# A change to a kernel

A Trainium2 kernel in raw Bass. Each change is traced through the code before it is run; then its result is given, and at the end why.

## The inputs

From the reference program:

~~~python
kernel_name = 'mk_prb_d1_jaxref_r4_b4ee80'
~~~

The reference program's inputs, by name, type and shape:

~~~text
L0_attn_x: float32 [2, 2048, 256]
L0_attn_Wq: float32 [256, 256]
L0_attn_Wk: float32 [256, 256]
L0_attn_Wv: float32 [256, 256]
L0_attn_Wo: float32 [256, 256]
L0_attn_bo: float32 [256]
L0_ffn_router_w: float32 [8, 256]
L0_ffn_expert_w1: float32 [8, 1024, 256]
L0_ffn_expert_w2: float32 [8, 256, 1024]
~~~

## The kernel

This version passes the check below. Parts that the changes do not touch are left out, as marked.

~~~python
from contextlib import ExitStack
import concourse.bass as bass
from concourse import mybir
ALU = mybir.AluOpType
ACT = mybir.ActivationFunctionType
F32 = mybir.dt.float32
F16 = mybir.dt.float16
I32 = mybir.dt.int32
AX = mybir.AxisListType.X
P = 128
B, SEQ, D = 2, 2048, 256
TOK = B * SEQ
NT = TOK // P
NW = SEQ // P
HEADS, LH, DH = 16, 4, 16
GD = (HEADS - LH) * DH
LD = LH * DH
KC = D // P
E, F, TOPK = 8, 1024, 2
FC = F // P
G = 2 * P
NG = (TOK * TOPK + E * (G - 1)) // G
NB = G // P * NG
PAD = P
BIG = 3.0e38
XS, WS, HS, AS = 256.0, 64.0, 16.0, 64.0
QS = 16.0
UN_XW, UN_AW, UN_HW = 1 / (XS * WS), 1 / (AS * WS), 1 / (HS * WS)
# ... lines 29 to 36 stand in the diff
        def sb(name, shape, dt=F32):
            return ctx.enter_context(nc.sbuf_tensor(name, shape, dt))
        def sem(name):
            return ctx.enter_context(nc.semaphore(name))
        def pair(name, shape, dt=F32):
            return [sb(f"{name}{b}", shape, dt) for b in range(2)]
        xn_rows = nc.dram_tensor("xn_rows", (TOK + PAD, D), F32).ap()
        w1h, w1l = sb("w1h", [P, E * KC * F], F16), sb("w1l", [P, E * KC * F], F16)
        w2h, w2l = sb("w2h", [P, E * FC * D], F16), sb("w2l", [P, E * FC * D], F16)
# ... lines 46 to 52 stand in the diff
        bias = sb("bias", [P, D])
        minus_half = sb("minus_half", [P, 1])
        scores = sb("scores", [P, NT, E])
        xin, xn, xb = pair("xin", [P, D]), pair("xn", [P, D]), pair("xb", [P, D])
        stats, mv = pair("stats", [P, 6]), pair("mv", [P, 2])
        veps, rstd = pair("veps", [P, 1]), pair("rstd", [P, 1])
        xth, xtl = pair("xth", [P, D], F16), pair("xtl", [P, D], F16)
        low_row = sb("low_row", [P, LH + 1])
        qm, qt, kt = pair("qm", [P, P], F16), pair("qt", [P, P], F16), pair("kt", [P, 2, 2 * P], F16)
        val = [pair(f"val{b}_", [P, VC]) for b in range(2)]
        qmax, qsum, qrec = pair("qmax", [P, 12]), pair("qsum", [P, 12]), pair("qrec", [P, 12])
# ... lines 64 to 77 stand in the diff
            for m in shape:
                n *= m
            flat = t[:].rearrange("p a b -> p (a b)") if len(t.shape) == 3 else (
                t[:].rearrange("p a b c -> p (a b c)") if len(t.shape) == 4 else t[:])
            if dt is F16:
                ap = flat[:, off:off + n // 2].bitcast(F16)
            else:
                ap = flat[:, off:off + n]
                if dt is not F32:
                    ap = ap.bitcast(dt)
            names = "abcd"[:len(shape)]
            if len(shape) == 1:
                return ap
            return ap.rearrange(f"p ({' '.join(names)}) -> p {' '.join(names)}",
                                **{c: m for c, m in zip(names[:-1], shape[:-1])})
        small = spare[1]
        c0 = 0
        sm = {}
        for name, shape, dt in (("m1", (NT,), F32), ("m2", (NT,), F32), ("pm", (NT,), F32), ("ed", (NT,), F32),
                                ("dn", (NT,), F32), ("val", (NT, TOPK, 2), F32), ("rk", (NT, TOPK), F32),
                                ("ri", (NT, TOPK), I32), ("rp", (NT, TOPK), I32),
                                ("pos", (NT * TOPK,), F32), ("blk", (NT * TOPK,), F32), ("order", (E,), F32),
                                ("one", (NT,), F32), ("pcol", (1,), F32), ("tok", (NT,), F32), ("jiota", (NG,), F32)):
            n = 1
            for m in shape:
                n *= m
            sm[name] = view(small, c0, *shape, dt=dt)
# ... lines 105 to 115 stand in the diff
        x_loaded = [sem(f"x_loaded{b}") for b in range(2)]
        xn_stored = [sem(f"xn_stored{b}") for b in range(2)]
# ... lines 118 to 131 stand in the diff
                    jobs.append((lambda n, k=k, m=m, c=c: wqk[n][:, k, m, :, c, :],
                                 wsrc[name][:, k, 0:LD].rearrange("p (h e) -> p h e", e=DH)))
        with nc.Block() as block:
            @block.sync
# ... lines 136 to 143 stand in the diff
                    sp.dma_start(stage[m][:], w[0:P, :]).then_inc(w_loaded[m], 16)
                sp.wait_ge(zeroed, 1)
                sp.dma_start(xn_rows[TOK:TOK + PAD, :], zero_rows).then_inc(padded, 16)
                sp.dma_start(out[TOK:TOK + PAD, :], zero_rows).then_inc(padded, 16)
                sp.wait_ge(got_c, 16)
                sp.wait_ge(padded, 32)
            @block.gpsimd
            def _(pool):
                pool.memset(ident[:], 0.0).then_inc(pool_const, 1)
                pool.memset(causal[:, 0:2 * P], 0.0).then_inc(pool_const, 1)
                pool.memset(causal[:, 2 * P:3 * P], BIG).then_inc(pool_const, 1)
# ... lines 155 to 167 stand in the diff
                        pool.affine_select(out=v, in_=v, compare_op=ALU.is_ge, fill=0.0, base=base,
                                           pattern=[[sign, width // DH], [0, DH]],
                                           channel_multiplier=mult).then_inc(pool_const, 1)
                        step += 1
                for base, mult, sign in ((-DH, 1, -32), (31, -1, 32)):
                    pool.wait_ge(pool_const, step)
                    pool.affine_select(out=low_row[:, 0:LH], in_=low_row[:, 0:LH], compare_op=ALU.is_ge, fill=0.0,
                                       base=base, pattern=[[sign, LH]], channel_multiplier=mult).then_inc(pool_const, 1)
                    step += 1
                pool.memset(sm["one"], 1.0)
                for name, pattern, base, mult in (("order", [-1, E], E, 0), ("jiota", [1, NG], 0, 0),
                                                  ("pcol", [0, 1], 0, 1), ("tok", [P, NT], -TOK, 1)):
                    ins = pool.iota(sm[name], pattern=[pattern], base=base, channel_multiplier=mult,
                                    allow_small_or_imprecise_dtypes=True)
                ins.then_inc(pool_const, 1)
                pool.wait_ge(s["veps_in"], 1)
# ... lines 184 to 201 stand in the diff
                dve.wait_ge(s["stats_in"], 1)
                dve.bn_aggr(mv[0][:], stats[0][:]).then_inc(s["aggregated"], 1)
                dve.wait_ge(s["aggregated"], 1)
                dve.tensor_scalar(veps[0][:], mv[0][:, 1:2], 1e-5, None, ALU.add).then_inc(s["veps_in"], 1)
                dve.wait_ge(s["rstd_in"], 1)
                dve.tensor_scalar(xn[0][:], xin[0][:], mv[0][:, 0:1], rstd[0][:], ALU.subtract,
                                  ALU.mult).then_inc(s["xn_in"], 1)
                for c, (dst, src) in enumerate(jobs):
# ... lines 210 to 217 stand in the diff
        def stepper(eng, name, first):
            value = eng.alloc_register(name)
            eng.reg_mov(value, first)
            def wait(semaphore, written_out=None):
                if written_out is not None:
                    eng.wait_ge(semaphore, written_out)
                else:
                    eng.wait_ge(semaphore, value)
                    eng.reg_add(value, value, 1)
            return wait
        class Step:
            def __init__(self, eng, i, b, u=None):
                self.eng, self.i, self.b, self.u = eng, i, b, i % 2 if u is None else u
            def has(self, off):
                return not isinstance(self.i, int) or 0 <= 2 * self.i + self.b + off < NT
            def last(self, n):
                return isinstance(self.i, int) and 2 * self.i + self.b == NT + n
            def row(self, off):
                return (self.b + off) % 2
            def window(self, off):
                return self.i + (self.b + off) // 2
            def odd(self, off):
                return (self.u + (self.b + off) // 2) % 2
            def own(self, off):
                return slice(self.odd(off) * P, (self.odd(off) + 1) * P)
            def first_row(self, off):
                return (self.row(off) * NW + self.window(off)) * P
            def wait(self, semaphore, off):
                c = self.b + off + 1
                if isinstance(self.i, int):
                    if 2 * self.i + c > 0:
                        self.eng.wait_ge(semaphore, 2 * self.i + c)
                else:
                    self.eng.wait_ge(semaphore, 2 * self.i + c)
# ... lines 252 to 267 left out
        def three(pe, dst, lhs, rhs, chunks):
            terms = [(k, a, c) for k in chunks for a, c in ((0, 0), (0, 1), (1, 0))]
            for n, (k, a, c) in enumerate(terms):
                ins = pe.matmul(dst, lhs(a, k), rhs(c, k), start=(n == 0), stop=(n == len(terms) - 1))
            return ins
        b_xnt, b_tok0, b_tok1, b_s, b_ctx, b_att, b_out = bank[0], bank[1], bank[2], bank[3:5], bank[5], bank[6], bank[7]
        TE = NT * E
        eq, oh1, oh2, rest = (view(ss, c * TE, NT, E) for c in range(4))
        rank, prod = view(spare[0], 0, NT, E), view(spare[0], TE, NT, E)
# ... lines 277 to 293 left out
        routed, rconst = sem("routed"), sem("rconst")
        gate_exp, counted, mapped = sem("gate_exp"), sem("counted"), sem("mapped")
        both_in, val_in, hot_in = sem("both_in"), sem("val_in"), sem("hot_in")
        vals_in, vals2_in, hot_used = sem("vals_in"), sem("vals2_in"), sem("hot_used")
        zeros_in = sem("zeros_in")
        def route_constants(pool):
            pool.wait_ge(s["att_ps"], NT)
# ... lines 301 to 307 left out
            pool.affine_select(out=tri, in_=tri, compare_op=ALU.is_gt, fill=0.0, base=0,
                               pattern=[[1, P]], channel_multiplier=-1).then_inc(rconst, 1)
        def route_values(pool):
            val = sm["val"].rearrange("p t c v -> p (t c) v")
            pool.wait_ge(val_in, 1)
            with pool.Fori(0, NT * TOPK // CH // MB) as i:
                for m in range(MB):
# ... lines 315 to 317 left out
                    pool.tensor_tensor(blk_vals[m][:, 0, :, :], onehot_blk[m][:, 0:1, :].to_broadcast([P, 2, NB]),
                                       val[:, col, :].rearrange("p c v -> p (c v)").unsqueeze(2)
                                       .to_broadcast([P, 2, NB]), ALU.mult).then_inc(vals_in, 1)
        def route_act(act):
            act.wait_ge(gate_exp, 1)
            act.activation(sm["ed"], sm["dn"], ACT.Exp).then_inc(gate_exp, 1)
            val = sm["val"].rearrange("p t c v -> p (t c) v")
            act.wait_ge(val_in, 1)
            with act.Fori(0, NT * TOPK // CH // MB) as i:
                for m in range(MB):
# ... lines 328 to 330 left out
                    for v in range(2):
                        ins = act.activation(blk_vals[m][:, 1, v, :], onehot_blk[m][:, 1, :], ACT.Copy,
                                             scale=val[:, col, v])
                    ins.then_inc(vals2_in, 1)
# ... lines 335 to 341 left out
        def route_tables(pe):
            pe.wait_ge(zeros_in, 1)
            pe.matmul(bank[2][:, 0:2 * NB], zeros[:, 0:P], zeros, start=True, stop=False, skip_group_check=True)
            with pe.Fori(0, NT * TOPK // CH // MB) as i:
                for m in range(MB):
                    pe.wait_ge(vals_in, MB * i + m + 1)
                    pe.wait_ge(vals2_in, MB * i + m + 1)
                    for c in range(CH):
                        ins = pe.matmul(bank[2][:, 0:2 * NB], onehot_pos[m][:, c, :],
# ... lines 351 to 364 left out
        def route_top2(dve):
# ... lines 366 to 376 left out
            dve.tensor_tensor(both, oh1, oh2, ALU.add).then_inc(both_in, 1)
            dve.tensor_tensor(sm["dn"], sm["m2"], sm["m1"], ALU.subtract).then_inc(gate_exp, 1)
        def route_slots(dve):
            dve.wait_ge(s["att_ps"], NT)
# ... lines 381 to 386 left out
            dve.tensor_copy(sm["val"][:, :, :, 0], sm["tok"].unsqueeze(2).to_broadcast([P, NT, TOPK])).then_inc(val_in, 1)
# ... lines 388 to 411 left out
        def route_onehots(dve):
            with dve.Fori(0, NT * TOPK // CH // MB) as i:
                for m in range(MB):
# ... lines 415 to 418 left out
                    dve.tensor_tensor(onehot_pos[m], pos_iota.unsqueeze(1).to_broadcast([P, CH, P]),
                                      sm["pos"][:, cols].unsqueeze(2).to_broadcast([P, CH, P]),
# ... lines 421 to 424 left out
            then(dve, dve.tensor_tensor(cmp, incb.unsqueeze(1).to_broadcast([P, NG, E]),
                                   sm["jiota"].unsqueeze(2).to_broadcast([P, NG, E]), ALU.is_le))
            then(dve, dve.tensor_reduce(ta[:, 0:NG], cmp, AX, ALU.add))
# ... lines 428 to 431 left out
            then(dve, dve.tensor_scalar(tb, table[:, 0, :], 0.0, sm["pcol"], ALU.is_equal, ALU.mult))
            then(dve, dve.scalar_tensor_tensor(out=slot_row, in0=table[:, 0, :], scalar=float(TOK), in1=tb,
                                          op0=ALU.add, op1=ALU.add))
        with nc.Block() as block:
            @block.sync
            def _(sp):
                def load_x(t, off):
                    sp.dma_start(xin[t.row(off)][:], x[DS(t.first_row(off), P), :]).then_inc(x_loaded[t.row(off)], 16)
                def load_weights(t, off):
                    m, w = t.row(off), (w1c, w2c)[t.row(off)]
                    sp.dma_start(stage[m][:], w[DS(t.window(off) * P, P), :]).then_inc(w_loaded[m], 16)
                def store_xn(t, off):
                    b = t.row(off)
                    t.wait(s["xn_in"], off)
                    sp.dma_start(xn_rows[DS(t.first_row(off), P), :], xn[b][:]).then_inc(xn_stored[b], 16)
                def step(t):
                    if t.has(-3):
                        b = t.row(-3)
                        t.wait(s["res_in"], -3)
                        sp.dma_start(out[DS(t.first_row(-3), P), :], res[b][:]).then_inc(res_stored[b], 16)
                    if t.has(-2):
                        b = t.row(-2)
                        t.wait(s["res_in"], -4)
                        sp.dma_start(xb[b][:], x[DS(t.first_row(-2), P), :]).then_inc(xb_loaded[b], 16)
# ... lines 456 to 462 left out
                first = Step(sp, 0, 0)
                store_xn(first, 0)
                load_x(first, 2)
                steps(sp, step)
                for b in range(2):
                    sp.wait_ge(xn_stored[b], 16 * NW)
                    sp.wait_ge(res_stored[b], 16 * NW)
            @block.gpsimd
            def _(pool):
                wait_hi = tile_stepper(pool, "hi_value", 0)
                def step(t):
                    if t.has(-1):
                        b = t.row(-1)
                        t.wait(s["kexp_in"], -1)
                        pool.tensor_tensor(ke[b][:, 0:GD], ke[b][:, 0:GD], krelu[b][:], ALU.add).then_inc(s["ke_in"], 1)
                    if t.has(1):
# ... lines 479 to 484 stand in the diff
                        if t.last(1):
                            route_constants(pool)
                        t.wait_dma(xb_loaded, -2)
                        pool.tensor_tensor(xb[b][:], xb[b][:], bias[:], ALU.add).then_inc(s["xb_in"], 1)
                    if t.has(0):
# ... lines 490 to 492 left out
                        pool.tensor_scalar(stage[m][:], stage[m][:], WS, 1.0, ALU.mult, ALU.mult).then_inc(s["stage_up"], 1)
                        t.wait(s["stage_up"], 0)
                        pool.tensor_tensor(lo[:, DS(t.window(0) * F, F)], stage[m][:], hi[:, DS(t.window(0) * F, F)],
                                           ALU.subtract).then_inc(s["stage_lo"], 1)
# ... lines 497 to 500 left out
                steps(pool, step)
                route_values(pool)
            @block.scalar
            def _(act):
                def step(t):
                    if t.has(0):
                        b = t.row(0)
                        t.wait(s["xnt"], 0)
                        t.wait(s["tok1"], -2)
                        act.activation(xth[b][:], b_xnt[:, 0:D], ACT.Copy, scale=XS).then_inc(s["xth_in"], 1)
                        hi = (w1h, w2h)[b]
# ... lines 512 to 522 stand in the diff
                            t.wait(s[f"negmax{half}"], -1)
                            t.wait(s["rrec_in"], -3)
                            for h in range(2 * half, 2 * half + 2):
                                ins = act.activation(ss[:, h, :], ss[:, h, :], ACT.Exp, scale=-1.0,
                                                     bias=negmax[b][:, h:h + 1], accum_out=rsum[b][:, h:h + 1])
# ... lines 528 to 536 stand in the diff
                        t.wait(s["qt_in"], -2)
                        act.activation(qm[b][:], b_xnt[:, D:D + P], ACT.Copy,
                                       scale=low_row[:, LH:LH + 1]).then_inc(s["qm_in"], 1)
                        t.wait(s["head3"], -2)
                        act.activation(kt[b][:, 0, t.own(0)], b_xnt[:, D + P:D + 2 * P], ACT.Copy,
                                       scale=QS * UN_XW).then_inc(s["kh_in"], 1)
                        t.wait(s["qsub_in"], 0)
                        act.activation(qs[b][:, 0:GD], qs[b][:, 0:GD], ACT.Exp, scale=UN_XW).then_inc(s["qexp_in"], 1)
                    if t.has(-1):
                        t.wait(s["pt_ps"], -1)
                        t.wait(s["att_ps"], -2)
                        act.activation(pt[:, 2:4, :, :], b_s[1][:].rearrange("p (h c n) -> p h c n", h=2, c=2),
                                       ACT.Copy).then_inc(s["ptb_in"], 1)
                    if t.has(0):
                        b = t.row(0)
                        t.wait(s["ctx_ps"], -2)
                        act.activation(ke[b][:, 0:GD], b_tok0[:, CK:CK + GD], ACT.Relu, scale=-UN_XW)\
                            .then_inc(s["kneg_in"], 1)
                        t.wait(s["ke_in"], -2)
                        act.activation(krelu[b][:], b_tok0[:, CK:CK + GD], ACT.Relu, scale=UN_XW)
                        act.activation(scores[:, DS(b * NW + t.window(0), 1), :], b_tok0[:, CR:CR + E], ACT.Copy,
                                       scale=UN_XW).then_inc(s["tok0_read"], 1)
                        t.wait(s["kneg_in"], 0)
                        act.activation(ke[b][:, 0:GD], ke[b][:, 0:GD], ACT.Exp, scale=-1.0).then_inc(s["kexp_in"], 1)
# ... lines 561 to 580 stand in the diff
                        t.wait(s["kt_in"], -1)
                        for k in range(KC):
                            ins = pe.transpose(b_xnt[:, k * P:(k + 1) * P], xn[b][:, k * P:(k + 1) * P], ident[:])
                        ins.then_inc(s["xnt"], 1)
                    if t.has(-1):
                        t.wait(s["kt_in"], -1)
# ... lines 587 to 615 stand in the diff
                        t.wait(s["qgt_in"], -2)
                        for g in range(2):
                            ins = pe.transpose(b_ctx[:, g * P:(g + 1) * P], qs[b][:, g * P:(g + 1) * P], ident[:])
                        ins.then_inc(s["qgt_ps"], 1)
                        t.wait(s["ke_in"], -1)
                        t.wait(s["v_in"], -1)
# ... lines 622 to 639 stand in the diff
                        t.wait(s["tok0_read"], -1)
                        xt = (xth[b], xtl[b])
                        lhs = lambda a, k: xt[a][:, k * P:(k + 1) * P]
                        three(pe, b_tok0[:, 0:CV], lhs, lambda c, k: wtok[c][:, k, 0:CV],
                              range(KC)).then_inc(s["tok0"], 1)
                        for m in range(2):
                            ins = three(pe, b_xnt[:, D + m * P:D + (m + 1) * P],
                                        lambda a, k: wqk[a][:, k, m, :, :, :].rearrange("p h c e -> p (h c e)"),
                                        lambda c, k: xt[c][:, k * P:(k + 1) * P], range(KC))
                        ins.then_inc(s["qk"], 1)
                    if t.has(-1):
                        for half in range(2):
                            t.wait(s[f"prob{half}"], -1)
                            for h in range(2 * half, 2 * half + 2):
                                for c in range(2):
                                    c0 = (h % 2) * 2 * P + c * P
                                    ins = pe.transpose(b_s[half][:, c0:c0 + P], ss[:, h, c * P:(c + 1) * P], ident[:])
                        ins.then_inc(s["pt_ps"], 1)
                    if t.has(0):
                        t.wait(s["v_in"], -1)
                        t.wait(s["new_in"], -1)
                        three(pe, b_tok1[:, 0:D], lhs, lambda c, k: wtok[c][:, k, CV:NTOKC],
                              range(KC)).then_inc(s["tok1"], 1)
                def step_or_route(t):
                    step(t)
# ... lines 665 to 669 left out
            def _(dve):
                def spread(ap, n):
                    return ap.unsqueeze(len(ap.shape)).to_broadcast([*ap.shape, n])
                def heads(ap):
                    return ap.rearrange("p (h e) -> p h e", e=DH)
# ... lines 675 to 680 left out
                def variance_of(t, off):
# ... lines 682 to 685 left out
                    dve.tensor_scalar(veps[b][:], mv[b][:, 1:2], 1e-5, None, ALU.add).then_inc(s["veps_in"], 1)
                def normed(t, off):
# ... lines 688 to 691 left out
                    dve.tensor_scalar(xn[b][:], xin[b][:], mv[b][:, 0:1], rstd[b][:], ALU.subtract,
                                      ALU.mult).then_inc(s["xn_in"], 1)
                def masked(t, half):
                    wait_scores[half](s[f"head{2 * half + 1}"], t)
                    mask = causal[:, 0:2 * P] if t.odd(-1) else causal[:, P:3 * P]
                    for h in (2 * half, 2 * half + 1):
                        c0 = (h % 2) * 2 * P
                        ins = dve.tensor_tensor_reduce(ss[:, h, :], b_s[half][:, c0:c0 + 2 * P], mask,
                                                       DH ** -0.5 / QS ** 2, BIG, ALU.add, ALU.min,
                                                       negmax[t.row(-1)][:, h:h + 1])
                    ins.then_inc(s[f"negmax{half}"], 1)
                def step(t):
                    if t.has(-3):
                        b = t.row(-3)
                        t.wait(s["pr_ps"], -3)
                        t.wait(s["xb_in"], -3)
# ... lines 708 to 713 stand in the diff
                        dve.scalar_tensor_tensor(out=xtl[b][:], in0=b_xnt[:, 0:D], scalar=XS, in1=xth[b][:],
                                                 op0=ALU.mult, op1=ALU.subtract).then_inc(s["xtl_in"], 1)
                    if t.has(1):
                        mean_of(t, 1)
                    if t.has(1):
                        variance_of(t, 1)
                    if t.has(-1):
                        t.wait(s["pt_ps"], -2)
# ... lines 722 to 735 stand in the diff
                        t.wait(s["ctx_ps"], -1)
# ... lines 737 to 754 stand in the diff
                    if t.has(-1):
                        b = t.row(-1)
                        t.wait(s["den_in"], -1)
                        dve.reciprocal(rden[b][:], den[b][:]).then_inc(s["rden_in"], 1)
                    if t.has(0):
                        b = t.row(0)
                        t.wait(s["tok0"], 0)
                        dve.tensor_reduce(qmax[b][:], heads(b_tok0[:, CQ:CQ + GD]), AX, ALU.max).then_inc(s["qmax_in"], 1)
                    if t.has(-1):
                        b = t.row(-1)
                        t.wait(s["rden_in"], -1)
                        dve.tensor_tensor(qgt[b][:].rearrange("p g (u n) -> p g u n", u=2),
                                          b_ctx[:, 0:D].rearrange("p (g u n) -> p g u n", g=2, u=2),
                                          spread(rden[b][:], P // 2), ALU.mult).then_inc(s["qgt_in"], 1)
                    if t.has(0):
# ... lines 770 to 772 left out
                        dve.tensor_tensor(heads(qs[b][:, 0:GD]), heads(b_tok0[:, CQ:CQ + GD]), spread(qmax[b][:], DH),
                                          ALU.subtract).then_inc(s["qsub_in"], 1)
# ... lines 775 to 778 left out
                    if t.has(0):
# ... lines 780 to 782 left out
                        dve.scalar_tensor_tensor(out=qt[b][:], in0=b_xnt[:, D:D + P], scalar=-QS * UN_XW, in1=qm[b][:],
                                                 op0=ALU.mult, op1=ALU.subtract).then_inc(s["qt_in"], 1)
                        dve.scalar_tensor_tensor(out=kt[b][:, 1, t.own(0)], in0=b_xnt[:, D + P:D + 2 * P],
                                                 scalar=QS * UN_XW, in1=kt[b][:, 0, t.own(0)],
                                                 op0=ALU.mult, op1=ALU.subtract).then_inc(s["kt_in"], 1)
                    if t.has(-1):
                        t.wait(s["pt_ps"], -1)
                        t.wait(s["att_ps"], -2)
                        dve.tensor_copy(pt[:, 0:2, :, :], b_s[0][:].rearrange("p (h c n) -> p h c n", h=2, c=2))\
                           .then_inc(s["pta_in"], 1)
                    if t.has(0):
                        b = t.row(0)
                        t.wait(s["qexp_in"], 0)
                        dve.tensor_reduce(qsum[b][:], heads(qs[b][:, 0:GD]), AX, ALU.add).then_inc(s["qsum_in"], 1)
                        t.wait(s["qsum_in"], 0)
                        dve.reciprocal(qrec[b][:], qsum[b][:]).then_inc(s["qrec_in"], 1)
                        t.wait(s["qrec_in"], 0)
                        dve.tensor_tensor(heads(qs[b][:, 0:GD]), heads(qs[b][:, 0:GD]), spread(qrec[b][:], DH),
                                          ALU.mult).then_inc(s["qn_in"], 1)
                def step_or_route(t):
                    step(t)
# ... lines 804 to 810 left out
        FQ = FC // 4
# ... lines 812 to 817 left out
        hh, hl = view(pt, 0, FC, G, dt=F16), view(spare[0], 0, FC, G, dt=F16)
        names = ("xgt xgh_in xgl_in h0 h1 h2 h3 hid0 hid1 hid2 hid3 hh0 hh1 hh2 hh3 hl0 hl1 hl2 hl3 "
                 "y_ps0 y_ps1 y_in0 y_in1 from_in to_in").split()
        e = {n: sem("e_" + n) for n in names}
        gathered = [sem(f"gathered{m}") for m in range(2)]
        scattered = [sem(f"scattered{m}") for m in range(2)]
# ... lines 824 to 839 left out
        with nc.Block() as block:
            @block.gpsimd
            def _(pool):
# ... lines 843 to 854 left out
                def step(i, m):
# ... lines 856 to 873 left out
            def _(pe):
                for n in ("xgt", "h0", "h1", "h2", "h3", "y_ps0", "y_ps1"):
                    pe.sem_inc(e[n], 2)
                def turn_rows(i, m, ahead):
# ... lines 878 to 882 left out
                    for h in range(H):
                        for c in range(KC):
                            c0 = c * G + h * P
                            ins = pe.transpose(bX[:, c0:c0 + P], xg[n][h][:, c * P:(c + 1) * P], ident[:])
                    ins.then_inc(e["xgt"], 1)
                def first(i, m, ahead, between=lambda: None):
# ... lines 889 to 894 left out
                    for f in range(FC):
# ... lines 896 to 899 left out
                        ins = three(pe, bH[f // FQ][:, f % FQ * G:(f % FQ + 1) * G],
# ... lines 901 to 904 left out
                def step(i, m):
# ... lines 906 to 908 left out
                    for h in range(H):
                        pe.wait_ge(e[f"y_in{h}"], upto(i, m, -1))
                        for f in range(FC):
                            if h == 0 and f % FQ == 0:
                                pe.wait_ge(e[f"hl{f // FQ}"], upto(i, m))
                            for a, c in ((0, 0), (0, 1), (1, 0)):
                                ins = pe.matmul(bY[h][:, 0:D], (hh, hl)[a][:, f, h * P:(h + 1) * P],
# ... lines 916 to 922 left out
            def _(act):
                for n in ("xgh_in", "hid0", "hid1", "hid2", "hid3", "hh0", "hh1", "hh2", "hh3"):
                    act.sem_inc(e[n], 2)
                def rows_hi(i, m, ahead):
# ... lines 927 to 931 left out
                    act.activation(xh[n].rearrange("p k n -> p (k n)"), bX[:], ACT.Copy,
                                   scale=XS).then_inc(e["xgh_in"], 1)
# ... lines 934 to 942 left out
                def step(i, m):
# ... lines 944 to 953 left out
            def _(dve):
# ... lines 955 to 971 left out
                def step(i, m):
# ... lines 973 to 1015 left out
~~~

## The check

Each version is built for the chip and then run in the instruction-level simulator with its race detector on. The run must end, and the outputs must be finite and agree with the reference within bounds. A version can fail by a data race, a semaphore race, a deadlock, NaN or inf, wrong values, a read of memory that it has not written, or a refusal by the build. The simulator fills memory that was never written with NaN and refuses most reads of bytes that still belong to an earlier tile. The race detector takes semaphore waits and drains, with what follows from them, as order. Queue order serves between TensorE's matmuls and transposes, except in the row-tile case below; on another engine it does not order a compute instruction's write after an earlier compute instruction's read, whatever the distance. It also counts as data races, when nothing orders them, two engines on one PSUM bank and 32-partition quadrant, reads included; two matmuls from different row tiles of one tiling mode into one bank and quadrant; and two Pool instructions in which different Q7 cores both read or both write the same 16 partitions, the cores being counted from each operand's start partition. A wait on an engine's compute instruction covers its earlier compute instructions. Most reads of SBUF or PSUM bytes last written under another tensor's name are refused, padding included.

## Change 1, to the kernel above

~~~diff
--- before.py
+++ after.py
@@ -29,8 +29,10 @@
 CQ, CK, CR, CV = 0, GD, 2 * GD, 2 * GD + E
 NTOKC = CV + D
 GA, GB = 128, 64
-CTX = GA + 1 + GB + 1
-VC = LD + CTX
+CTX = 1 + GA + GB + 1
+CB = 1 + GA
+VL = 2 * LD
+VC = VL + CTX
 DS = bass.ds
 def block_kernel(nc, x, wq, wk, wv, wo, bo, rwt, w1c, w2c, out):
     with ExitStack() as ctx:
@@ -46,7 +48,8 @@
         stage = pair("stage", [P, F])
         wtok = [sb(f"wtok{n}", [P, KC, NTOKC], F16) for n in "hl"]
         wqk = [sb(f"wqk{n}", [P, KC, 2, LH, 2, DH], F16) for n in "hl"]
-        wout = [sb(f"wout{n}", [P, KC, D], F16) for n in "hl"]
+        wout = [sb(f"wout{n}", [P, 3, D], F16) for n in "hl"]
+        wide_row, low_bit = sb("wide_row", [P, 1]), sb("low_bit", [P, 1])
         ident = sb("ident", [P, P])
         causal = sb("causal", [P, 3 * P])
         ctx_mask = sb("ctx_mask", [P, CTX])
@@ -64,14 +67,14 @@
         qs, krelu, ke = pair("qs", [P, D]), pair("krelu", [P, GD]), pair("ke", [P, D])
         ss, pt = sb("ss", [P, LH, 2 * P]), sb("pt", [P, LH, 2, P])
         spare = pair("spare", [P, LH, 2 * P])
-        negmax, rsum, rrec = pair("negmax", [P, LH]), pair("rsum", [P, LH]), pair("rrec", [P, LH])
+        negmax, rsum, rrec = pair("negmax", [P, LH]), pair("rsum", [P, LH]), pair("rrec", [P, 2 * LD])
         cum, cum0 = pair("cum", [P, CTX]), pair("cum0", [P, CTX])
         new0, new1 = pair("new0", [P, CTX]), pair("new1", [P, CTX])
         den, rden = pair("den", [P, 2, 2]), pair("rden", [P, 2, 2])
         qgt = pair("qgt", [P, 2, P])
         attn, res = pair("attn", [P, D]), pair("res", [P, D])
         rows_from, rows_to = pair("rows_from", [P, 2], I32), pair("rows_to", [P, 2], I32)
-        ath, atl = pair("ath", [P, D], F16), pair("atl", [P, D], F16)
+        ath, atl = pair("ath", [P, 3 * P], F16), pair("atl", [P, 3 * P], F16)
         bank = [ctx.enter_context(nc.psum_tensor(f"bank{n}", [P, 512], F32)) for n in range(8)]
         def view(t, off, *shape, dt=F32):
             n = 1
@@ -105,11 +108,11 @@
             c0 += n if dt is not F16 else (n + 1) // 2
         got_w, got_c = sem("got_w"), sem("got_c")
         pool_const, zeroed, padded = sem("pool_const"), sem("zeroed"), sem("padded")
-        w_hi, w_lo = sem("w_hi"), sem("w_lo")
+        w_hi, w_lo, low_in = sem("w_hi"), sem("w_lo"), sem("low_in")
         names = ("stats_in aggregated veps_in rstd_in xn_in xb_in xnt xth_in xtl_in tok0 qk tok1 qm_in kh_in qt_in kt_in "
                  "v_in kneg_in kexp_in qmax_in qsub_in qexp_in tok0_read qsum_in qrec_in qn_in ke_in qgt_ps "
                  "head0 head1 head2 head3 negmax0 negmax1 prob0 prob1 pt_ps pta_in ptb_in ctx_ps new0_in new_in "
-                 "cum0_in den_in rden_in qgt_in att_ps rrec_in lin_in attn_in cum_in at_ps ath_in atl_in pr_ps res_in "
+                 "cum0_in den_in rden_in qgt_in att_ps rrec_in latt_in cum_in ath_in atl_in loch_in locl_in pr_ps res_in "
                  "stage_up stage_hi stage_lo").split()
         opened = sem("opened")
         s = {n: sem(n) for n in names}
@@ -118,14 +121,15 @@
         res_stored = [sem(f"res_stored{b}") for b in range(2)]
         xb_loaded = [sem(f"xb_loaded{b}") for b in range(2)]
         w_loaded = [sem(f"w_loaded{b}") for b in range(2)]
-        wsrc = {"q": ss[:, 0:2, :], "k": ss[:, 2:4, :], "v": spare[0][:, 0:2, :], "o": spare[0][:, 2:4, :]}
+        wsrc = {"q": ss[:, 0:2, :], "k": ss[:, 2:4, :], "v": spare[0][:, 0:2, :]}
+        osrc = view(pt, 0, 3, D)
         rsrc = qs[0][:, 0:KC * E].rearrange("p (k e) -> p k e", k=KC)
         zero_rows = kt[0][:].rearrange("p a n -> p (a n)").bitcast(F32)
         jobs = [(lambda n: wtok[n][:, :, CQ:CQ + GD], wsrc["q"][:, :, LD:D]),
                 (lambda n: wtok[n][:, :, CK:CK + GD], wsrc["k"][:, :, LD:D]),
                 (lambda n: wtok[n][:, :, CR:CR + E], rsrc),
                 (lambda n: wtok[n][:, :, CV:CV + D], wsrc["v"]),
-                (lambda n: wout[n][:], wsrc["o"])]
+                (lambda n: wout[n][:], osrc)]
         for k in range(KC):
             for m, name in enumerate("qk"):
                 for c in range(2):
@@ -136,8 +140,14 @@
             def _(sp):
                 for b in range(2):
                     sp.dma_start(xin[b][:], x[b * SEQ:b * SEQ + P, :]).then_inc(x_loaded[b], 16)
-                for name, w in (("q", wq), ("k", wk), ("v", wv), ("o", wo)):
+                for name, w in (("q", wq), ("k", wk), ("v", wv)):
                     sp.dma_start(wsrc[name], w.rearrange("(k p) n -> p k n", p=P)).then_inc(got_w, 16)
+                sp.dma_start(osrc[:, 0, :], wo[LD:LD + GA, :]).then_inc(got_w, 16)
+                for c in range(2):
+                    sp.dma_start(osrc[c * GB:(c + 1) * GB, 1, :], wo[LD + GA:D, :]).then_inc(got_w, 16)
+                    for h in range(LH):
+                        p0 = 2 * DH * h + DH * c
+                        sp.dma_start(osrc[p0:p0 + DH, 2, :], wo[h * DH:(h + 1) * DH, :]).then_inc(got_w, 16)
                 sp.dma_start(rsrc, rwt.rearrange("(k p) n -> p k n", p=P)).then_inc(got_w, 16)
                 sp.dma_start(bias[:], bo.partition_broadcast(P)).then_inc(got_c, 16)
                 for m, w in enumerate((w1c, w2c)):
@@ -155,13 +165,16 @@
                 pool.memset(ctx_mask[:], 1.0).then_inc(pool_const, 1)
                 pool.memset(minus_half[:], -0.5).then_inc(pool_const, 1)
                 pool.memset(low_row[:], -QS * UN_XW).then_inc(pool_const, 1)
-                pool.wait_ge(pool_const, 6)
+                pool.memset(wide_row[:], AS).then_inc(pool_const, 1)
+                pool.wait_ge(pool_const, 7)
+                pool.affine_select(out=wide_row[:], in_=wide_row[:], compare_op=ALU.is_ge, fill=0.0, base=-GB,
+                                   pattern=[[0, 1]], channel_multiplier=1).then_inc(pool_const, 1)
                 pool.affine_select(out=ident[:], in_=ident[:], compare_op=ALU.not_equal, fill=1.0, base=0,
                                    pattern=[[-1, P]], channel_multiplier=1).then_inc(pool_const, 1)
                 pool.affine_select(out=causal[:, P:2 * P], in_=causal[:, P:2 * P], compare_op=ALU.is_ge,
                                    fill=BIG, base=0, pattern=[[-1, P]], channel_multiplier=1).then_inc(pool_const, 1)
-                step = 8
-                for c0, width in ((0, GA), (GA + 1, GB)):
+                step = 10
+                for c0, width in ((1, GA), (CB, GB)):
                     v = ctx_mask[:, c0:c0 + width].rearrange("p (h e) -> p h e", e=DH)
                     for base, mult, sign in ((0, 1, -DH), (DH - 1, -1, DH)):
                         pool.wait_ge(pool_const, step)
@@ -184,18 +197,18 @@
                 pool.tensor_tensor(rstd[0][:], veps[0][:], minus_half[:], ALU.pow).then_inc(s["rstd_in"], 1)
             @block.scalar
             def _(act):
-                act.wait_ge(got_w, 80)
+                act.wait_ge(got_w, 16 * 15)
                 for dst, src in jobs:
                     act.activation(dst(0), src, ACT.Copy, scale=WS).then_inc(w_hi, 1)
             @block.vector
             def _(dve):
                 for b in range(2):
                     dve.memset(kt[b][:], 0.0).then_inc(zeroed, 1)
-                    dve.memset(val[b][1][:, 0:LD], 0.0)
+                    dve.memset(val[b][1][:, 0:VL], 0.0)
                     dve.memset(cum[b][:], 0.0)
                     dve.memset(ke[b][:, GD:D], 0.0)
                     for odd in range(2):
-                        dve.memset(val[b][odd][:, LD + GA:LD + GA + 1], 1.0)
+                        dve.memset(val[b][odd][:, VL:VL + 1], 1.0)
                         dve.memset(val[b][odd][:, VC - 1:VC], 1.0)
                 dve.wait_ge(x_loaded[0], 16)
                 dve.bn_stats(stats[0][:], xin[0][:]).then_inc(s["stats_in"], 1)
@@ -210,8 +223,10 @@
                     dve.wait_ge(w_hi, c + 1)
                     dve.scalar_tensor_tensor(out=dst(1), in0=src, scalar=WS, in1=dst(0),
                                              op0=ALU.mult, op1=ALU.subtract).then_inc(w_lo, 1)
-                dve.wait_ge(pool_const, 14)
-                dve.tensor_reduce(low_row[:, LH:LH + 1], low_row[:, 0:LH], AX, ALU.add)
+                dve.wait_ge(pool_const, 16)
+                dve.tensor_reduce(low_row[:, LH:LH + 1], low_row[:, 0:LH], AX, ALU.add).then_inc(low_in, 1)
+                dve.wait_ge(low_in, 1)
+                dve.tensor_scalar(low_bit[:], low_row[:, LH:LH + 1], -1 / (QS * UN_XW), None, ALU.mult)
                 dve.wait_ge(w_lo, len(jobs))
                 for b in range(2):
                     dve.memset(qs[b][:, GD:D], 0.0)
@@ -479,6 +494,10 @@
                         rstd_of(t, 1)
                     if t.has(-2):
                         b = t.row(-2)
+                        t.wait(s["loch_in"], -2)
+                        t.wait(s["pr_ps"], -4)
+                        pool.tensor_tensor(atl[b][:, 2 * P:3 * P], attn[b][:, 0:P], ath[b][:, 2 * P:3 * P],
+                                           ALU.subtract).then_inc(s["locl_in"], 1)
                         t.wait(s["new_in"], -2)
                         t.wait(s["att_ps"], -2)
                         pool.tensor_tensor(cum[b][:], cum0[b][:], new1[b][:], ALU.add).then_inc(s["cum_in"], 1)
@@ -512,11 +531,6 @@
                         t.wait_dma(w_loaded, 0)
                         act.activation(hi[:, DS(t.window(0) * F, F)], stage[b][:], ACT.Copy, scale=WS)\
                             .then_inc(s["stage_hi"], 1)
-                    if t.has(-2):
-                        b = t.row(-2)
-                        t.wait(s["att_ps"], -2)
-                        t.wait(s["at_ps"], -4)
-                        act.activation(attn[b][:, LD:D], b_att[:, LD:D], ACT.Copy).then_inc(s["lin_in"], 1)
                     for half in range(2):
                         if t.has(-1):
                             b = t.row(-1)
@@ -528,9 +542,18 @@
                             ins.then_inc(s[f"prob{half}"], 1)
                         if half == 0 and t.has(-2):
                             b = t.row(-2)
-                            t.wait(s["at_ps"], -2)
+                            t.wait(s["att_ps"], -2)
                             t.wait(s["pr_ps"], -4)
-                            act.activation(ath[b][:], b_out[:, 0:D], ACT.Copy, scale=AS).then_inc(s["ath_in"], 1)
+                            t.wait(s["locl_in"], -4)
+                            act.activation(ath[b][:, 0:P], b_att[:, 0:P], ACT.Copy, scale=AS)
+                            act.activation(attn[b][:, P:D], b_att[:, 3 * P:4 * P], ACT.Copy, scale=AS)
+                            act.activation(ath[b][:, P:2 * P], b_att[:, P:2 * P], ACT.Copy,
+                                           scale=wide_row[:]).then_inc(s["ath_in"], 1)
+                    if t.has(-2):
+                        b = t.row(-2)
+                        t.wait(s["latt_in"], -2)
+                        act.activation(ath[b][:, 2 * P:3 * P], attn[b][:, 0:P], ACT.Copy,
+                                       scale=low_bit[:]).then_inc(s["loch_in"], 1)
                     if t.has(0):
                         b = t.row(0)
                         t.wait(s["qk"], 0)
@@ -561,20 +584,36 @@
                         t.wait(s["att_ps"], -2)
                         t.wait(s["tok1"], 0)
                         v = val[b][t.odd(0)]
-                        act.activation(v[:, 0:LD + GA], b_tok1[:, 0:LD + GA], ACT.Copy, scale=UN_XW)
-                        act.activation(v[:, LD + GA + 1:VC - 1], b_tok1[:, LD + GA:D], ACT.Copy,
+                        act.activation(v[:, 0:VL].rearrange("p (h c e) -> p h c e", h=LH, c=2),
+                                       b_tok1[:, 0:LD].rearrange("p (h e) -> p h e", e=DH).unsqueeze(2)
+                                       .to_broadcast([P, LH, 2, DH]), ACT.Copy, scale=UN_XW)
+                        act.activation(v[:, VL + 1:VC - 1], b_tok1[:, LD:D], ACT.Copy,
                                        scale=UN_XW).then_inc(s["v_in"], 1)
                 steps(act, step)
                 route_act(act)
             @block.tensor
             def _(pe):
+                def scores_of(t, h):
+                    if t.has(-1):
+                        b, c0, r = t.row(-1), (h % 2) * 2 * P, slice(32 * h, 32 * h + 32)
+                        if h % 2:
+                            t.wait(s[f"head{h - 1}"], -1)
+                        for a in range(2):
+                            ins = pe.matmul(b_s[h // 2][:, c0:c0 + 2 * P], qt[b][r, :], kt[b][r, a, :],
+                                            start=(a == 0), stop=(a == 1))
+                        ins.then_inc(s[f"head{h}"], 1)
                 def step(t):
                     if t.has(-3):
                         b = t.row(-3)
                         t.wait(s["atl_in"], -3)
+                        t.wait(s["locl_in"], -3)
+                        t.wait(s["res_in"], -4)
                         at = (ath[b], atl[b])
-                        three(pe, b_out[:, D:2 * D], lambda a, k: at[a][:, k * P:(k + 1) * P],
-                              lambda c, k: wout[c][:, k, :], range(KC)).then_inc(s["pr_ps"], 1)
+                        terms = [(0, 0, 0), (0, 0, 1), (0, 1, 0), (1, 1, 0), (1, 1, 1), (2, 1, 0), (2, 1, 1)]
+                        for n, (k, a, c) in enumerate(terms):
+                            ins = pe.matmul(b_out[:, D:2 * D], at[a][:, k * P:(k + 1) * P], wout[c][:, k, :],
+                                            start=(n == 0), stop=(n == len(terms) - 1))
+                        ins.then_inc(s["pr_ps"], 1)
                     if t.has(0):
                         b = t.row(0)
                         t.wait(s["xn_in"], 0)
@@ -587,29 +626,28 @@
                     if t.has(-2):
                         t.wait(s["ptb_in"], -2)
                         t.wait(s["pta_in"], -2)
-                    for h in range(LH):
-                        if h % 2 and t.has(-1):
-                            t.wait(s[f"head{h - 1}"], -1)
-                        for a in range(2):
-                            if t.has(-1):
-                                b, c0, r = t.row(-1), (h % 2) * 2 * P, slice(32 * h, 32 * h + 32)
-                                ins = pe.matmul(b_s[h // 2][:, c0:c0 + 2 * P], qt[b][r, :], kt[b][r, a, :],
-                                                start=(a == 0), stop=(a == 1))
-                                if a == 1:
-                                    ins.then_inc(s[f"head{h}"], 1)
-                            if t.has(-2):
-                                b, c = t.row(-2), slice(h * DH, (h + 1) * DH)
-                                pe.matmul(b_att[:, c], pt[:, h, a, :], val[b][a][:, c],
-                                          start=(a == 0), stop=(a == 1))
+                    scores_of(t, 0)
+                    scores_of(t, 2)
                     if t.has(-2):
                         b = t.row(-2)
+                        t.wait(s["rrec_in"], -2)
+                        t.wait(s["atl_in"], -3)
+                        for a in range(2):
+                            for h in range(LH):
+                                r = slice(32 * h, 32 * h + 32)
+                                pe.matmul(b_att[r, 2 * P:3 * P], val[b][a][:, r], pt[:, h, a, :],
+                                          start=(a == 0), stop=(a == 1))
+                        pe.transpose(b_att[:, 3 * P:4 * P], rrec[b][:], ident[:])
                         t.wait(s["qgt_in"], -2)
                         for u, state in enumerate((cum[b], cum0[b])):
                             r = slice(64 * u, 64 * u + 64)
-                            pe.matmul(b_att[r, LD:LD + GA], qgt[b][:, 0, r], state[:, 0:GA], start=True, stop=True)
-                            ins = pe.matmul(b_att[r, LD + GA:D], qgt[b][:, 1, r], state[:, GA + 1:GA + 1 + GB],
-                                            start=True, stop=True)
+                            pe.matmul(b_att[:, r], state[:, 1:CB], qgt[b][:, 0, r], start=True, stop=True)
+                            for c in range(2):
+                                ins = pe.matmul(b_att[c * GB:(c + 1) * GB, P + 64 * u:P + 64 * u + 64],
+                                                state[:, CB:CB + GB], qgt[b][:, 1, r], start=True, stop=True)
                         ins.then_inc(s["att_ps"], 1)
+                    scores_of(t, 1)
+                    scores_of(t, 3)
                     if t.has(-1):
                         b = t.row(-1)
                         t.wait(s["qn_in"], -1)
@@ -622,18 +660,11 @@
                         v = val[b][t.odd(-1)]
                         for u, dst in ((0, b_ctx[:, D:D + CTX]), (1, b_tok1[:, D:D + CTX])):
                             r = slice(64 * u, 64 * u + 64)
-                            pe.matmul(dst[:, 0:GA + 1], ke[b][r, 0:GA], v[r, LD:LD + GA + 1],
+                            pe.matmul(dst[:, 0:CB], ke[b][r, 0:GA], v[r, VL:VL + CB],
                                       start=True, stop=True)
-                            ins = pe.matmul(dst[:, GA + 1:CTX], ke[b][r, GA:2 * GA], v[r, LD + GA + 1:VC],
+                            ins = pe.matmul(dst[:, CB:CTX], ke[b][r, GA:2 * GA], v[r, VL + CB:VC],
                                             start=True, stop=True)
                         ins.then_inc(s["ctx_ps"], 1)
-                    if t.has(-2):
-                        b = t.row(-2)
-                        t.wait(s["attn_in"], -2)
-                        t.wait(s["res_in"], -3)
-                        for k in range(KC):
-                            ins = pe.transpose(b_out[:, k * P:(k + 1) * P], attn[b][:, k * P:(k + 1) * P], ident[:])
-                        ins.then_inc(s["at_ps"], 1)
                     if t.has(0):
                         b = t.row(0)
                         t.wait(s["xtl_in"], 0)
@@ -708,6 +739,11 @@
                         t.wait_dma(res_stored, -5)
                         dve.scalar_tensor_tensor(out=res[b][:], in0=b_out[:, D:2 * D], scalar=UN_AW, in1=xb[b][:],
                                                  op0=ALU.mult, op1=ALU.add).then_inc(s["res_in"], 1)
+                    if t.has(-2):
+                        b = t.row(-2)
+                        t.wait(s["prob1"], -2)
+                        dve.reciprocal(rrec[b][:].rearrange("p (h e) -> p h e", e=32), spread(rsum[b][:], 32))\
+                           .then_inc(s["rrec_in"], 1)
                     if t.has(0):
                         b = t.row(0)
                         t.wait(s["xth_in"], 0)
@@ -722,14 +758,12 @@
                         masked(t, 0)
                     if t.has(-2):
                         b = t.row(-2)
-                        t.wait(s["prob1"], -2)
-                        dve.reciprocal(rrec[b][:], rsum[b][:]).then_inc(s["rrec_in"], 1)
-                    if t.has(-2):
-                        b = t.row(-2)
-                        t.wait(s["rrec_in"], -2)
-                        t.wait(s["lin_in"], -2)
-                        dve.tensor_tensor(heads(attn[b][:, 0:LD]), heads(b_att[:, 0:LD]), spread(rrec[b][:], DH),
-                                          ALU.mult).then_inc(s["attn_in"], 1)
+                        t.wait(s["ath_in"], -2)
+                        dve.tensor_tensor(attn[b][:, 0:P], b_att[:, 2 * P:3 * P], attn[b][:, P:D],
+                                          ALU.mult).then_inc(s["latt_in"], 1)
+                        dve.scalar_tensor_tensor(out=atl[b][:, 0:2 * P], in0=b_att[:, 0:2 * P], scalar=AS,
+                                                 in1=ath[b][:, 0:2 * P], op0=ALU.mult,
+                                                 op1=ALU.subtract).then_inc(s["atl_in"], 1)
                     if t.has(-1):
                         b = t.row(-1)
                         masked(t, 1)
@@ -737,18 +771,13 @@
                         t.wait(s["cum_in"], -3)
                         dve.tensor_tensor(new0[b][:], b_ctx[:, D:D + CTX], ctx_mask[:], ALU.mult).then_inc(s["new0_in"], 1)
                         dve.tensor_tensor(new1[b][:], b_tok1[:, D:D + CTX], ctx_mask[:], ALU.mult).then_inc(s["new_in"], 1)
-                        dve.tensor_scalar(den[b][:, :, 0], cum[b][:, GA:CTX:GB + 1], 1e-6, None, ALU.add)
+                        dve.tensor_scalar(den[b][:, :, 0], cum[b][:, 0:CTX:CTX - 1], 1e-6, None, ALU.add)
                         t.wait(s["new0_in"], -1)
                         dve.tensor_tensor(cum0[b][:], cum[b][:], new0[b][:], ALU.add).then_inc(s["cum0_in"], 1)
-                    if t.has(-2):
-                        b = t.row(-2)
-                        t.wait(s["ath_in"], -2)
-                        dve.scalar_tensor_tensor(out=atl[b][:], in0=b_out[:, 0:D], scalar=AS, in1=ath[b][:],
-                                                 op0=ALU.mult, op1=ALU.subtract).then_inc(s["atl_in"], 1)
                     if t.has(-1):
                         b = t.row(-1)
                         t.wait(s["cum0_in"], -1)
-                        dve.tensor_scalar(den[b][:, :, 1], cum0[b][:, GA:CTX:GB + 1], 1e-6, None,
+                        dve.tensor_scalar(den[b][:, :, 1], cum0[b][:, 0:CTX:CTX - 1], 1e-6, None,
                                           ALU.add).then_inc(s["den_in"], 1)
                     if t.has(1):
                         normed(t, 1)
~~~

### Trace

**Step 1. Hunks in order.**
- Constants: CTX = 194, CB = 129, VL = 128, VC = 322.
- `wout` grows to three blocks; `wide_row` and `low_bit` are new.
- `rrec` becomes [P,128]; `ath`/`atl` become [P,384].
- Semaphores `low_in`, `latt_in`, `loch_in`, `locl_in` appear; `lin_in`, `attn_in`, `at_ps` go.
- The `wo` staging moves to `osrc` in `pt`, with repeated rows.
- Pool constants: one memset and one select are added, and counts move. `got_w` is awaited at 240. `low_bit` is made on DVE.
- Pool main loop gains `locl`. ACT evacuates `b_att` in three pieces and later makes `loch`. `val` holds each local head twice.
- PE: attention comes out transposed, the scores are split around it, the `attn` transposes go, and the projection has seven terms.
- DVE: a wide reciprocal moves early; `latt` and `atl` follow `ath_in`; `den` takes columns 0 and 193.

**Step 2. Space.** The visible SBUF allocations are close to the limit, so they are added in bytes.
- Expert weights 131072, stage 8192, wtok 5184, wqk 2048, wout 3072, two new columns 8: 149576.
- ident to scores: 512+1536+776+1024+4+1024 gives 154452.
- xin/xn/xb 6144, statistics 80, xth/xtl 2048, low_row 20, qm/qt 1024, kt 2048, val 4×1288=5152, q statistics 288: 171256.
- qs, krelu, ke 5632; ss, pt, spare 16384; negmax, rsum, rrec 1088: 194360.
- cum family 6208, den/rden 64, qgt 2048, attn/res 4096, rows 32, ath/atl 3072: 209880.

The Trainium skill's SBUF page leaves about 208 KiB, or 212992 bytes. About 3.1 KB remains, enough for small padding. Any allocation in left-out lines cannot be counted.

**Step 3. Setup counts.** `got_w`: 3 + 1 + 2×(1+4) + 1 = 15 DMAs, so `act.wait_ge(got_w, 16 * 15)` is the full total. `osrc` takes 768 of the 1024 columns of `pt`. Block 0 has 128 rows, block 1 has 64 twice, and block 2 has p0 = 32h+16c for 16 rows, which covers 0..127. Every byte is written before the ACT and DVE reads.

`pool_const`: seven memsets, then three selects make 10. Four `ctx_mask` selects make 14 and two `low_row` selects make 16, which is DVE's wait. `step = 10` agrees.

**Step 4. Are the split bits right?** `low_row` survives for p in 32h+16..32h+31, with value -2^-10. Its sum times -1024 gives `low_bit` = 1 there and 0 elsewhere. The reduce is ordered before the `tensor_scalar` by `low_in`. `wide_row` is AS for p ≥ 64, otherwise 0.

Where the bit is 0, `ath` is 0 and `atl` holds the rounded high part; on the twin row `atl` holds the remainder. The weights of blocks 1 and 2 repeat by the same rows, so terms (1,1,0),(1,1,1),(2,1,0),(2,1,1) give high plus low times both weight halves. Block 0 has the three ordinary terms. All carry AS: `latt` gets it through `attn[:, P:D]`, scaled by AS. The algebra closes.

**Step 5. Layout.** `v[:, VL+1:VC-1]` is 129..320, 192 columns, matching `b_tok1[:, 64:256]`. The ones at 128 and 321 are memset. The context products are 129 and 65 columns wide, and D+CTX = 450 fits a bank. `0:CTX:CTX-1` names 0 and 193, the ones columns. The mask keeps them and selects from 1 and from 129.

Local: `val` columns 32h..32h+31 by `pt` gives [32, queries]. Transposed `rrec` has 1/rsum of head h on rows 32h..32h+31, so the product matches row by row. For window 0, `val[b][1][:, 0:VL]` is zeroed in full.

**Step 6. Written-bits of `b_att`.** With `a` outside, h = 0..3 each start in their own quadrant, then a = 1 adds. Could a later head's start clear an earlier head's bits? The PSUM page makes the zero region the bank by the quadrants written, and each head writes one quadrant, so no. The transpose and linear products follow, when no sum is open; clearing bits leaves data. Every product here contracts over 128 partitions, so there is one row tile. Output partitions 0/32/64/96 and 0/64 are legal column positions.

**Step 7. Scores.** Heads 0 and 2 go to different banks. Head 1 waits `head0` and head 3 waits `head2`, so different row tiles in one bank stay ordered. DVE reads bank 3 only after `head1`, bank 4 only after `head3`. The earlier readers are awaited by `ptb_in` and `pta_in`.

**Step 8. `b_att` between engines.** ACT reads after `att_ps(-2)`. DVE reads after `ath_in(-2)`, which is on ACT's last read, so their bank reads do not overlap. PE's next write waits `atl_in(-3)`, on DVE's last read; `latt` is earlier on DVE. Bank 7 is written after `res_in(-4)`, its only remaining reader.

**Step 9. Buffer reuse, same b two tiles later.**
- `ath` 0:256: ACT waits `pr_ps(-4)`, behind `atl_in(-4)`.
- `ath` 256:384: Pool's read is covered by `locl_in(-4)`, awaited by ACT.
- `attn` 128:256: DVE's old read is covered by `latt_in(-4)`, awaited earlier by ACT.
- `attn` 0:128: DVE waits `ath_in(-2)`, behind ACT's `locl_in(-4)` and its own earlier `loch`.
- `atl`: DVE is covered by `pr_ps(-4)` through `ath_in`; Pool waits it directly.
- `rrec`: PE's read ended at `att_ps(-4)`, reached by DVE through `ath_in(-4)`. `rsum` is rewritten after `rrec_in(-3)`.
- `val`: the write waits `att_ps(-2)`, the last reader of that slot.

PE's projection waits both `atl_in(-3)` and `locl_in(-3)`.

**Step 10. Deadlock, middle trip n = 10.** PE projects tile 7 from the previous trip's results, starts heads 0 and 2 of tile 9, and waits for `rrec_in` of tile 8. DVE gives that after tile 7's `pr_ps` and the previous trip's `prob1`. PE raises `att_ps` of 8, then heads 1 and 3. DVE masks half 0, ACT exponentiates it and raises `ath_in` of 8. DVE makes `latt`/`atl`, masks half 1; ACT finishes half 1, then makes `loch`. Pool's `rstd` and `ke` come before its new wait, so nothing in the chain waits on Pool behind `loch`. At n = 2 the -4 waits are skipped; at n = NT+2 only tile NT-1's projection remains. No cycle appears.

**Step 11. Removed waits and operands.** `at_ps` guarded `attn` and `b_out[:, 0:D]`, both re-covered above. `cum` readiness reaches PE through `qgt_in(-2)`. Each DVE operation has at most one PSUM tensor input; Pool touches only SBUF. The routing views and the end of PE's `step_or_route` are partly left out and cannot be checked.

**Step 12. Forecast.** No fault is found. The riskiest access is DVE's read of `b_att` beside ACT's, closed by `t.wait(s["ath_in"], -2)`. The remaining doubt lies in left-out routing views and the thin SBUF margin. The version is expected to pass.

Verdict before the run: it passes the check (chance of passing: 84 in 100).

### Result

The version passed the check.

## Why change 1 passed

A near version deadlocked:

~~~text
DeadlockException: Deadlock detected!
simulate(): machine quiescent with 67 timeline(s) still parked — deadlock:
  core 0 I-1548: parked on SemWait { wait: SyncWait { sync_type: semaphore, id: 156, ant_name: Some("rrec_in"), wait_mode: sem_ge_imm, wait_value: Some(1), wait_reg: None }, receive_overhead_ns: 29 }
  core 0 I-221: parked on SemWait { wait: SyncWait { sync_type: semaphore, id: 113, ant_name: Some("xn_in"), wait_mode: sem_ge_imm, wait_value: Some(4), wait_reg: None }, receive_overhead_ns: 0 }
[cut]
~~~

From that version to this one:

~~~diff
--- before.py
+++ after.py
@@ -740,4 +740,9 @@
                         dve.scalar_tensor_tensor(out=res[b][:], in0=b_out[:, D:2 * D], scalar=UN_AW, in1=xb[b][:],
                                                  op0=ALU.mult, op1=ALU.add).then_inc(s["res_in"], 1)
+                    if t.has(-2):
+                        b = t.row(-2)
+                        t.wait(s["prob1"], -2)
+                        dve.reciprocal(rrec[b][:].rearrange("p (h e) -> p h e", e=32), spread(rsum[b][:], 32))\
+                           .then_inc(s["rrec_in"], 1)
                     if t.has(0):
                         b = t.row(0)
@@ -752,8 +757,4 @@
                         t.wait(s["pt_ps"], -2)
                         masked(t, 0)
-                    if t.has(-2):
-                        b = t.row(-2)
-                        t.wait(s["prob1"], -2)
-                        dve.reciprocal(rrec[b][:].rearrange("p (h e) -> p h e", e=32), spread(rsum[b][:], 32)).then_inc(s["rrec_in"], 1)
                     if t.has(-2):
                         b = t.row(-2)
~~~

The likeliest break is the ring between PE and DVE made by the split of the scores. PE issues `scores_of(t, 0)` and `scores_of(t, 2)`, then stops at `t.wait(s["rrec_in"], -2)`; heads 1 and 3 come after it. DVE's `masked(t, 0)` waits for `head1`. The reciprocal that raises `rrec_in` must therefore stand before `masked(t, 0)` on DVE, and here it does: it needs only `prob1` of tile -2, which was masked and exponentiated a trip earlier.

The near version had the reciprocal after `masked(t, 0)`. On the first trip with both a tile -1 and a tile -2, DVE waited for `head1` of tile 1, PE for `rrec_in` of tile 0. The message shows `rrec_in` parked at value 1, that first tile. The parked `xn_in` wait for 4 is likely the store of the fourth tile, starved because `normed(t, 1)` follows on DVE; the DVE wait itself is cut.

The deciding rule comes from the code and the message: each engine meets its waits in program order, so a producer placed behind a wait for something that its consumer raises only after taking the product never runs. Such a ring would hang a chip as well (not run).

The trace in hindsight. The forecast was right. Step 10 decided it: "DVE gives that after tile 7's `pr_ps` and the previous trip's `prob1`", then `att_ps`, then heads 1 and 3, then the half 0 mask. That is the order the near version breaks. Step 12 names the `b_att` read as riskiest and passes over this wait, though step 10 had closed it. The byte total 209880, the 15 loads and the 16 constants recount correctly. Steps 2 and 11 left doubts on unprinted lines; the pass settles the space and the routing views for the simulator.

To carry over. When a new wait is put between two groups of matmuls on PE, find where the engine that meets it makes the value, and check that it does so before it waits for any matmul of the later group.
